# A change to a kernel

A Trainium2 kernel in raw Bass. Each change is traced through the code before it is run; then its result is given, and at the end why.

## The inputs

From the reference program:

~~~python
kernel_name = 'mk_decoder_postln_d1_seqx_r4_6172a6'
~~~

The reference program's inputs, by name, type and shape:

~~~text
x: float32 [1, 2048, 256]
ctx_1024: float32 [1, 1601, 256]
L0_attn_u: float32 [256, 16]
L0_attn_v: float32 [256, 16]
L0_attn_decay_logit: float32 [16]
L0_attn_alpha_logit: float32 [16]
L0_attn_k_base_gate_logit: float32 []
L0_attn_k_base_kernel: float32 [4]
L0_attn_proj_w: float32 [256, 256]
L0_attn_proj_b: float32 [256]
L0_attn_norm1_w: float32 [256]
L0_attn_norm2_w: float32 [256]
L0_attn_mlp_w1: float32 [256, 1024]
L0_attn_mlp_b1: float32 [1024]
L0_attn_mlp_w2: float32 [1024, 256]
L0_attn_mlp_b2: float32 [256]
L0_xattn_Wq: float32 [256, 256]
L0_xattn_Wk: float32 [256, 256]
L0_xattn_Wv: float32 [256, 256]
L0_xattn_gru_wi: float32 [768, 256]
L0_xattn_gru_wh: float32 [768, 256]
L0_xattn_gru_bi: float32 [768]
L0_xattn_gru_bh: float32 [768]
L0_xattn_slot_norm_w: float32 [256]
L0_xattn_input_norm_w: float32 [256]
L0_ffn_router_w: float32 [256, 8]
L0_ffn_router_b: float32 [8]
L0_ffn_expert_bias: float32 [8]
L0_ffn_w1: float32 [8, 256, 1024]
L0_ffn_b1: float32 [8, 1024]
L0_ffn_w2: float32 [8, 1024, 256]
L0_ffn_b2: float32 [8, 256]
~~~

## The kernel

This version passes the check below. Parts that the changes do not touch are left out, as marked.

~~~python
from contextlib import ExitStack
import concourse.bass as bass
from concourse import mybir
F32 = mybir.dt.float32
F32R = mybir.dt.float32r
I32 = mybir.dt.int32
ALU = mybir.AluOpType
ACT = mybir.ActivationFunctionType
AX_X = mybir.AxisListType.X
P = 128
T = 2048
D = 256
DH = D // P
NT = T // P
CH = 512
NC = T // CH
TPC = CH // P
# ... lines 18 to 21 left out
F = 4 * D
FT = F // P
M = 1601
MT = -(-M // P)
MROWS = [min(P, M - m * P) for m in range(MT)]
ITERS = 3
NE = 8
# ... lines 29 to 33 left out
def bc(ap, axis, n):
    return ap.unsqueeze(axis).broadcast_to([*ap.shape[:axis], n, *ap.shape[axis:]])
# ... lines 36 to 46 left out
def rsqrt_steps(v, chain, y, x, tmp):
    chain.step(v.tensor_scalar(tmp.bitcast(I32), x.bitcast(I32), 1, None, ALU.logical_shift_right))
    chain.step(v.tensor_scalar(y.bitcast(I32), tmp.bitcast(I32), -1.0, RSQRT_MAGIC, ALU.mult, ALU.add))
    for _ in range(NEWTON):
# ... lines 51 to 57 left out
def decay_attention_and_mlp(nc, io, shared):
    ident, ones, sT = shared["ident"], shared["ones"], shared["sT"]
    with ExitStack() as ctx:
        def sb(name, shape, dt=F32):
            return ctx.enter_context(nc.sbuf_tensor(name, shape, dt))
        def sem(name):
            return ctx.enter_context(nc.semaphore(name))
        bank = [ctx.enter_context(nc.psum_tensor(f"a_bank{i}", [P, CH], F32)) for i in range(8)]
# ... lines 66 to 70 left out
        hT_hi = sb("a_hT_hi", [P, DH, 3 * CH], F32R)
        hT_lo = sb("a_hT_lo", [P, DH, 3 * CH], F32R)
        g32 = sb("a_g32", [P, 2, CH])
        g_hi = sb("a_g_hi", [P, FT, CH], F32R)
        g_lo = sb("a_g_lo", [P, FT, CH], F32R)
        w1_32 = sb("a_w1_32", [P, DH * F])
        w2_32 = n2[:].rearrange("p a t d -> p (a t d)")
        w1_hi = sb("a_w1_hi", [P, DH, F], F32R)
        w1_lo = sb("a_w1_lo", [P, DH, F], F32R)
        w2_hi = sb("a_w2_hi", [P, FT, D], F32R)
        w2_lo = sb("a_w2_lo", [P, FT, D], F32R)
# ... lines 82 to 84 left out
        cols = sb("a_cols", [P, 2 * DH + FT])
# ... lines 86 to 89 left out
        expo = sb("a_expo", [P, 2, NSUB + 1], I32)
# ... lines 91 to 126 left out
        def chunk(c):
            return slice(c * CH, (c + 1) * CH)
        PROJ_BANKS = (0, 1, 6, 7)
        block = ctx.enter_context(nc.Block())
        @block.sync
        def _(sp):
            sp.dma_start(x[:], io["x"].rearrange("(t p) d -> p t d", p=P)).then_inc(ld_x, 16)
            sp.wait_ge(ld_xT, 16)
            sp.dma_start(w1_32[:].rearrange("p (c f) -> p c f", c=DH),
                         io["mlp_w1"].rearrange("(c p) f -> p c f", p=P)).then_inc(ld_mlp, 16)
            sp.dma_start(w2_32.rearrange("p (c f) -> p c f", c=FT),
                         io["mlp_w2"].rearrange("(c p) f -> p c f", p=P)).then_inc(ld_mlp, 16)
            for c in range(NC):
                ts = slice(c * TPC, (c + 1) * TPC)
                sp.wait_ge(x1_ok, c + 1)
                sp.dma_start(io["x1"].rearrange("(t p) d -> p t d", p=P)[:, ts], h2[:, ts]).then_inc(x1_out, 16)
            sp.wait_ge(x1_out, 16 * NC)
        @block.gpsimd
        def _(pool):
# ... lines 146 to 192 left out
        @block.scalar
        def _(act):
            act.wait_ge(zeroed, 1)
            act.dma_start(sg[:, 0:R], io["decay"].partition_broadcast(P)).then_inc(ld_t, 16)
            act.dma_start(sg[:, R:2 * R], io["alpha"].partition_broadcast(P)).then_inc(ld_t, 16)
            act.dma_start(sg[64:64 + R, 2 * R:2 * R + 1], io["decay"].unsqueeze(1)).then_inc(ld_t, 16)
            act.dma_start(sg[:, 2 * R + 1:], io["gate"].partition_broadcast(P)).then_inc(ld_t, 16)
            act.dma_start(traw[:], io["taps"].partition_broadcast(P)).then_inc(ld_t, 16)
# ... lines 201 to 204 left out
            for i, name in enumerate(("norm1_w", "proj_b", "mlp_b2")):
                act.dma_start(rows[:, i], io[name].partition_broadcast(P)).then_inc(ld_w, 16)
# ... lines 207 to 238 left out
            def high_part(c):
                for h in range(DH):
                    act.wait_ge(hT_mm, DH * c + h + 1)
                    act.activation(hT_hi[:, h, chunk(c % 3)], bank[2 + (c % 2) * 2 + h][:], ACT.Copy,
                                   scale=cols[:, 2 + h:3 + h]).then_inc(hT_hi_ok, 1)
            def take_x1(c):
                for h in range(DH):
                    act.wait_ge(x1_mm, DH * c + h + 1)
                    act.activation(sT[:, h, chunk(c)], bank[2 + (c % 2) * 2 + h][:], ACT.Copy).then_inc(x1_sb, 1)
# ... lines 248 to 251 left out
            for c in range(NC):
                for f in range(FT):
                    n = c * FT + f
# ... lines 255 to 265 left out
        def low_part(v, c):
            for h in range(DH):
                v.wait_ge(hT_hi_ok, DH * c + h + 1)
                v.scalar_tensor_tensor(out=hT_lo[:, h, chunk(c % 3)], in0=bank[2 + (c % 2) * 2 + h][:],
                                       scalar=cols[:, 2 + h:3 + h], in1=hT_hi[:, h, chunk(c % 3)].bitcast(F32),
                                       op0=ALU.mult, op1=ALU.subtract).then_inc(hT_lo_ok, 1)
        @block.vector
        def _(v):
# ... lines 274 to 367 left out
            for c in range(NC):
                for f in range(FT):
                    n = c * FT + f
# ... lines 371 to 390 left out
        @block.tensor
        def _(pe):
# ... lines 393 to 472 left out
            for c in range(NC):
                pe.wait_ge(hT_lo_ok, DH * (c + 1))
                for f in range(FT):
                    n = c * FT + f
# ... lines 477 to 479 left out
                    for h in range(DH):
                        last = three_pass(pe, bank[6 + f % 2][:], w1_hi[:, h, fs], w1_lo[:, h, fs],
                                          hT_hi[:, h, chunk(c % 3)], hT_lo[:, h, chunk(c % 3)], h == 0, h == DH - 1)
# ... lines 483 to 489 left out
                for j in range(TPC):
# ... lines 491 to 493 left out
                    for f in range(FT):
                        pe.wait_ge(g_ok, c * FT + f + 1)
                        last = three_pass(pe, bank[t % 2][:, 0:D], g_hi[:, f, j * P:(j + 1) * P], g_lo[:, f, j * P:(j + 1) * P],
                                          w2_hi[:, f], w2_lo[:, f], f == 0, f == FT - 1)
# ... lines 498 to 500 left out
def cross_attention(nc, io, shared):
    ident, ones, sT = shared["ident"], shared["ones"], shared["sT"]
    HALF = T // 2
    G = 3 * D
    V_STEPS, v_steps = NC * (1 + RSQRT_STEPS) + MT * (NC + 2) + 2 + NC * DH * 2, []
    with ExitStack() as ctx:
        def sb(name, shape, dt=F32, stack=ctx):
            return stack.enter_context(nc.sbuf_tensor(name, shape, dt))
        def sem(name, stack=ctx):
# ... lines 510 to 519 stand in the diff
        wh_lo = sb("x_wh_lo", [P, DH, G], F32R)
        rs16 = sb("x_rs16", [P, MT])
        bias = sb("x_bias", [P, 4 * DH])
        def hs(h):
            return slice(h * P, (h + 1) * P)
        def chunk(c):
            return slice(c * CH, (c + 1) * CH)
        sn_hi = sb("x_sn_hi", [P, DH, T], F32R)
        sn_lo = sb("x_sn_lo", [P, DH, T], F32R)
        diag = sb("x_diag", [P, 2, CH])
# ... lines 530 to 536 left out
        class SlotNorm:
# ... lines 538 to 541 left out
            def squares(self, act, g, c):
                if self.reused(c):
                    act.wait_ge(stat_mm, g - 1)
                act.activation(self.sq[c % 2], sT[:, :, chunk(c)], ACT.Square).then_inc(sq_ok, 1)
# ... lines 546 to 570 left out
            def normed(self, v, g, c):
# ... lines 572 to 575 left out
                v.tensor_tensor(self.u32[c % 2], sT[:, :, chunk(c)], bc(bank[6 + c % 2], 1, DH), ALU.mult).then_inc(prod_ok, 1)
            def normed_hi(self, act, g, c):
                act.wait_ge(prod_ok, g + 1)
                act.activation(sn_hi[:, :, chunk(c)], self.u32[c % 2], ACT.Copy).then_inc(sn_hi_ok, 1)
            def normed_lo(self, v, g, c):
                v.wait_ge(sn_hi_ok, g + 1)
                v.tensor_tensor(sn_lo[:, :, chunk(c)], self.u32[c % 2], sn_hi[:, :, chunk(c)].bitcast(F32),
                                ALU.subtract).then_inc(sn_lo_ok, 1)
        with ExitStack() as pre:
            first_sq = sb("y_sq", [P, 2, DH, CH], stack=pre)
            first_u32 = sb("y_u32", [P, 2, DH, CH], stack=pre)
            first = SlotNorm([first_sq[:, i] for i in range(2)], [first_u32[:, i] for i in range(2)], first=True)
# ... lines 588 to 594 stand in the diff
        acc = sb("x_acc", [P, T])
# ... lines 596 to 602 stand in the diff
        U = [e[:, c].rearrange("p (h n) -> p h n", h=DH) for c in range(2)] + [room[:, DH * c:DH * (c + 1)] for c in range(2)]
        u_hi = [p_hi[:, i].rearrange("p (h n) -> p h n", h=DH) for i in range(2)]
        u_lo = [p_lo[:, i].rearrange("p (h n) -> p h n", h=DH) for i in range(2)]
        norm = SlotNorm(sq, u32)
        (score_mm, neg_ok, exp_ok, inv_ok, p_hi_ok, p_lo_ok, acc_ok, upd_mm) = (
            sem(n) for n in ("score_mm", "neg_ok", "exp_ok", "inv_ok", "p_hi_ok", "p_lo_ok", "acc_ok", "upd_mm"))
        (U_ok, s_hi_ok, s_lo_ok, row_mm, rdiag_ok, rbc_mm, u_ok, u_hi_ok, u_lo_ok) = (
# ... lines 610 to 613 left out
        Q = 2 * MT
        def turn(q):
            if q < MT - 1:
                return 0, q
            return {MT - 1: (1, 0), MT: (0, MT - 1)}.get(q, (1, q - MT))
        block = ctx.enter_context(nc.Block())
        @block.scalar
        def _(act):
            with act.Fori(0, ITERS) as it:
# ... lines 623 to 629 stand in the diff
                def slots_hi(c):
                    act.activation(sn_hi[:, :, chunk(c)], sT[:, :, chunk(c)], ACT.Copy).then_inc(s_hi_ok, 1)
                def take_updates(c):
                    b = 4 + DH * c if c < 2 else DH * (c - 2)
                    act.activation(U[c], psum[:, b:b + DH], ACT.Copy).then_inc(U_ok, 1)
                def updates_hi(c):
# ... lines 636 to 642 left out
                for m in range(MT):
                    n = MROWS[m]
                    if m == MT - 1:
                        weights_hi(MT - 1)
                    act.wait_ge(neg_ok, it * MT + m + 1)
                    if m == 0:
                        act.wait_ge(sn_lo_ok, it * NC + NC)
                    for half in range(2):
# ... lines 651 to 657 stand in the diff
                    act.wait_ge(inv_ok, it * MT + m + 1)
                    weights_hi(m if m < MT - 1 else MT)
                for m in range(1, MT):
                    weights_hi(MT + m)
                    if m == 2:
                        act.wait_ge(upd_mm, it * Q + MT + 1)
                        act.wait_ge(acc_ok, (it + 1) * MT * NC)
                        act.wait_ge(p_lo_ok, it * Q + MT + 1)
# ... lines 666 to 669 left out
                act.wait_ge(upd_mm, (it + 1) * Q)
                act.wait_ge(p_lo_ok, (it + 1) * Q)
# ... lines 672 to 691 left out
                        act.activation(z, bank[2], ACT.Sigmoid, bias=bias[:, DH + h:DH + h + 1]).then_inc(z_ok, 1)
                        act.wait_ge(arg_ok, it * GH + i + 1)
                        act.activation(new, arg, ACT.Tanh, bias=bias[:, 2 * DH + h:2 * DH + h + 1]).then_inc(n_ok, 1)
        @block.vector
        def _(v):
            with v.Fori(0, ITERS) as it:
# ... lines 698 to 704 stand in the diff
                        v.wait_ge(acc_ok, it * MT * NC + (m - 1) * NC + c + 1)
                        v.scalar_tensor_tensor(out=acc[0:n, chunk(c)], in0=src, scalar=inv[0:n, m, 2:3],
                                               in1=acc[0:n, chunk(c)], op0=ALU.mult, op1=ALU.add).then_inc(acc_ok, 1)
# ... lines 708 to 714 stand in the diff
                    v.scalar_tensor_tensor(out=p_lo[0:n, q % 2], in0=src, scalar=inv[0:n, m, 2:3],
                                           in1=p_hi[0:n, q % 2].bitcast(F32), op0=ALU.mult,
                                           op1=ALU.subtract).then_inc(p_lo_ok, 1)
                norm.rms(v, k, it * NC + NC - 1, NC - 1)
                for m in range(MT):
                    n = MROWS[m]
# ... lines 721 to 736 left out
                    v.wait_ge(exp_ok, it * Q + 2 * m + 2)
# ... lines 738 to 746 left out
                def slots_lo(c):
                    v.wait_ge(s_hi_ok, it * NC + c + 1)
                    v.tensor_tensor(sn_lo[:, :, chunk(c)], sT[:, :, chunk(c)], sn_hi[:, :, chunk(c)].bitcast(F32),
# ... lines 750 to 775 left out
                for c in range(NC):
# ... lines 777 to 779 left out
                    for h in range(DH):
                        i = c * DH + h
                        r, z, arg, new = (gates[i % 2][:, j] for j in range(4))
                        s = sT[:, h, chunk(c)]
# ... lines 784 to 791 left out
                        v.wait_ge(hr_ok, it * GH + i + 1)
                        v.wait_ge(in_mm, it * GH + i + 1)
                        v.tensor_tensor(arg, arg, bank[3], ALU.add).then_inc(arg_ok, 1)
                        v.wait_ge(n_ok, it * GH + i + 1)
                        k.step(v.tensor_tensor(s, s, new, ALU.subtract))
                        k.step(v.tensor_tensor(s, s, z, ALU.mult))
                        v.tensor_tensor(s, s, new, ALU.add).then_inc(s_ok, 1)
# ... lines 799 to 804 stand in the diff
                norm.add_squares(pool, it * NC + NC - 1, NC - 1)
                for c in range(NC - 1):
                    norm.add_squares(pool, (it + 1) * NC + c, c)
        @block.tensor
        def _(pe):
            with pe.Fori(0, ITERS) as it:
                def update(q):
                    half, m = turn(q)
                    n = MROWS[m]
                    pe.wait_ge(p_lo_ok, it * Q + q + 1)
                    for c in range(2):
                        for h in range(DH):
                            b = (4 if half == 0 else 0) + DH * c + h
                            last = three_pass(pe, bank[b], v_hi[0:n, m, hs(h)], v_lo[0:n, m, hs(h)],
                                              p_hi[0:n, q % 2, chunk(c)], p_lo[0:n, q % 2, chunk(c)], m == 0, m == MT - 1)
                    last.then_inc(upd_mm, 1)
                for m in range(MT):
                    n = MROWS[m]
                    ks = slice(m * P, m * P + n)
                    for c in range(NC):
# ... lines 825 to 830 left out
                        elif c % 2 == 0:
                            pe.wait_ge(exp_ok, it * Q + 2 * (m - 1) + c // 2 + 1)
                        for h in range(DH):
                            last = three_pass(pe, bank[c][0:n], kq_hi[:, h, ks], kq_lo[:, h, ks],
                                              sn_hi[:, h, chunk(c)], sn_lo[:, h, chunk(c)], h == 0, h == DH - 1)
# ... lines 836 to 838 left out
                pe.wait_ge(exp_ok, (it + 1) * Q)
# ... lines 840 to 844 left out
                for m in range(1, MT):
                    update(MT + m)
                    if m == 5:
                        pe.wait_ge(acc_ok, (it + 1) * MT * NC)
# ... lines 849 to 854 left out
                def gate(b, e_from, h, c, parts, counted):
                    cols = slice(e_from * D + h * P, e_from * D + (h + 1) * P)
                    slots = [(wh_hi, wh_lo, sn_hi[:, k, chunk(c)], sn_lo[:, k, chunk(c)], k) for k in range(DH)]
# ... lines 858 to 865 left out
                for c in range(NC):
                    after = (it + 1) * NC + c - 1
                    pe.wait_ge(s_lo_ok, it * NC + c + 1)
                    for h in range(DH):
# ... lines 870 to 874 left out
                        gate(0, 2, h, c, "s", hn_mm)
                        if i > 0:
                            pe.wait_ge(r_ok, it * GH + i)
                        gate(1, 0, h, c, "su", r_mm)
# ... lines 879 to 882 left out
                        gate(2, 1, h, c, "su", z_mm)
# ... lines 884 to 887 left out
                        gate(3, 2, h, c, "u", in_mm)
# ... lines 889 to 891 left out
def prepare_context(nc, io, ctx, bank, dest):
# ... lines 893 to 895 left out
    def sb(name, shape, dt=F32):
        return ctx.enter_context(nc.sbuf_tensor("y_" + name, shape, dt))
    def sem(name):
        return ctx.enter_context(nc.semaphore("y_" + name))
    cx = sb("cx", [P, MT, D])
    cxT = sb("cxT", [P, DH, M])
# ... lines 902 to 919 left out
    keys = [(h, c) for c in range(-(-M // CH)) for h in range(DH)]
    gru = [(h, n0, min(CH, G - n0)) for h in range(DH) for n0 in range(0, G, CH)]
    with nc.Block() as block:
        @block.sync
        def _(sp):
            for t, name in ((wq, "Wq"), (wk, "Wk"), (wv, "Wv")):
                sp.dma_start(t[:], io[name].rearrange("(c p) f -> p c f", p=P)).then_inc(ld_w, 16)
            sp.dma_start(cols[:], io["x_cols"]).then_inc(ld_w, 16)
            sp.dma_start(cxT[:], io["ctxT"].rearrange("(c p) t -> p c t", p=P)).then_inc(ld_cT, 16)
            sp.wait_ge(zeroed, 1)
            sp.dma_start(cx[:, 0:FULL], io["ctx"][0:FULL * P].rearrange("(t p) d -> p t d", p=P)).then_inc(ld_c, 16)
            sp.dma_start(cx[0:MROWS[-1], FULL], io["ctx"][FULL * P:]).then_inc(ld_c, 16)
            sp.dma_start(wiT[:], io["gru_wiT"].rearrange("(c p) f -> p c f", p=P)).then_inc(ld_g, 16)
            sp.dma_start(whT[:], io["gru_whT"].rearrange("(c p) f -> p c f", p=P)).then_inc(ld_g, 16)
            sp.dma_start(bi[:], io["gru_cols"]).then_inc(ld_g, 16)
        @block.gpsimd
        def _(pool):
            for c in range(FIRST):
                norm.add_squares(pool, c, c)
            pool.wait_ge(wh_hi_ok, 1)
            pool.tensor_tensor(wh_lo[:], whT[:], wh_hi[:].bitcast(F32), ALU.subtract).then_inc(wh_lo_ok, 1)
            pool.wait_ge(v_hi_ok, 2)
            pool.tensor_tensor(v_lo[:, VG[1]], v32[:, VG[1]], v_hi[:, VG[1]].bitcast(F32), ALU.subtract).then_inc(wh_lo_ok, 1)
            pool.wait_ge(wh_lo_ok, 2)
        @block.scalar
        def _(act):
            norm.squares(act, 0, 0)
            norm.squares(act, 1, 1)
            norm.normed_hi(act, 0, 0)
            norm.squares(act, 2, 2)
            def keys_hi(i):
                h, c = keys[i]
                n = min(CH, M - c * CH)
                act.wait_ge(kq_mm, i + 1)
                act.activation(kq_hi[:, h, c * CH:c * CH + n], bank[KEY_BANKS[i % DEEP]][:, 0:n], ACT.Copy,
                               scale=cols[:, DH + h:DH + h + 1]).then_inc(kq_hi_ok, 1)
            keys_hi(0)
            norm.normed_hi(act, 1, 1)
            keys_hi(1)
            act.wait_ge(ld_c, 32)
            for m in range(MT):
                if m >= 2:
                    act.wait_ge(squares, m - 1)
                act.activation(junk[:, m % 2], cx[:, m], ACT.Square, accum_out=ss[:, m:m + 1]).then_inc(squares, 1)
            keys_hi(2)
            norm.normed_hi(act, 2, 2)
            keys_hi(3)
            for i in range(4, len(keys)):
                keys_hi(i)
            act.wait_ge(ld_g, 48)
            act.activation(wh_hi[:], whT[:], ACT.Copy).then_inc(wh_hi_ok, 1)
            act.wait_ge(v32_ok, MT)
            for g in range(2):
                act.activation(v_hi[:, VG[g]], v32[:, VG[g]], ACT.Copy).then_inc(v_hi_ok, 1)
            for i, (h, n0, n) in enumerate(gru):
                act.wait_ge(wi_mm, i + 1)
                act.activation(wi_hi[:, h, n0:n0 + n], bank[4 + i][:, 0:n], ACT.Copy,
                               scale=cols[:, h:h + 1]).then_inc(wi_hi_ok, 1)
        @block.vector
        def _(v):
# ... lines 980 to 989 left out
            def keys_lo(i):
                h, c = keys[i]
                n = min(CH, M - c * CH)
                v.wait_ge(kq_hi_ok, i + 1)
                v.scalar_tensor_tensor(out=kq_lo[:, h, c * CH:c * CH + n], in0=bank[KEY_BANKS[i % DEEP]][:, 0:n],
                                       scalar=cols[:, DH + h:DH + h + 1],
                                       in1=kq_hi[:, h, c * CH:c * CH + n].bitcast(F32),
# ... lines 997 to 1027 left out
        @block.tensor
        def _(pe):
            norm.square_sums(pe, 0, 0)
            norm.square_sums(pe, 1, 1)
            pe.wait_ge(ld_w, 64)
            for h in range(DH):
                for k in range(DH):
                    last = pe.matmul(bank[h][:, 0:D], wk[:, k, h * P:(h + 1) * P], wq[:, k], start=(k == 0), stop=(k == DH - 1))
                last.then_inc(wkq_mm, 1)
            norm.broadcast(pe, 0, 0)
            norm.square_sums(pe, 2, 2)
            pe.wait_ge(wkq_ok, DH)
            pe.wait_ge(ld_cT, 16)
            for i, (h, c) in enumerate(keys):
                if i == 1 or i == 3:
                    norm.broadcast(pe, (i + 1) // 2, (i + 1) // 2)
                n = min(CH, M - c * CH)
                if i >= DEEP:
                    pe.wait_ge(kq_lo_ok, i - DEEP + 1)
                for k in range(DH):
                    last = pe.matmul(bank[KEY_BANKS[i % DEEP]][:, 0:n], wkq[:, k, h * P:(h + 1) * P], cxT[:, k, c * CH:c * CH + n],
                                     start=(k == 0), stop=(k == DH - 1))
                last.then_inc(kq_mm, 1)
            pe.wait_ge(ld_g, 48)
            pe.wait_ge(prod_ok, FIRST)
            for i, (h, n0, n) in enumerate(gru):
                for k in range(DH):
                    last = pe.matmul(bank[4 + i][:, 0:n], wv[:, k, h * P:(h + 1) * P], wiT[:, k, n0:n0 + n],
                                     start=(k == 0), stop=(k == DH - 1))
                last.then_inc(wi_mm, 1)
SLOTS = 256
SH = SLOTS // P
TOP = 2
TILES = T * TOP // SLOTS + NE - 1
ROWS = TILES * SLOTS
PLACES = ROWS // P
assert PLACES <= P
# ... lines 1065 to 1070 left out
    for t in tiles:
        mark = k.mark(v.bn_aggr(mv[:, t], stats[:, t]))
    v.wait_ge(k.sem, mark)
    k.step(v.tensor_scalar(nb[:, sl], mv[:, sl, 1], EPS_LN, None, ALU.add))
    rsqrt_steps(v, k, rs[:, sl], nb[:, sl], tmp[:, sl])
    v.scalar_tensor_tensor(out=nb[:, sl], in0=mv[:, sl, 0], scalar=-1.0, in1=rs[:, sl], op0=ALU.mult,
                           op1=ALU.mult).then_inc(counted, 1)
# ... lines 1078 to 1083 stand in the diff
    with ExitStack() as ctx:
        def sb(name, shape, dt=F32):
            return ctx.enter_context(nc.sbuf_tensor("r_" + name, shape, dt))
        def sem(name):
            return ctx.enter_context(nc.semaphore("r_" + name))
        bank = [ctx.enter_context(nc.psum_tensor(f"r_bank{i}", [P, CH], F32)) for i in range(8)]
        TURN_BANKS = (0, 1, 6, 7)
# ... lines 1091 to 1097 left out
        earlier_i = sb("earlier_i", [P, NE], I32)
        tile_no = sb("tile_no", [P, TILES], I32)
        lane_i = sb("lane_i", [P, P], I32)
        row_i = sb("row_i", [P, TOP, NT], I32)
        spare_i = sb("spare_i", [P, PLACES], I32)
        earlier, tile_f, lane, row, spare = (sb(n, t.shape) for n, t in (
# ... lines 1104 to 1109 left out
        chosen = [sb(f"chosen{k}", [P, NT, NE]) for k in range(TOP)]
# ... lines 1111 to 1114 left out
        cnt = sb("cnt", [P, NE], I32)
# ... lines 1116 to 1118 left out
        pf = sb("pf", [P, TOP, NT])
        pi, hi_i, lo_i = (sb(n, [P, KT], I32) for n in ("pi", "hi_i", "lo_i"))
        hi_f, lo_f = sb("hi_f", [P, KT]), sb("lo_f", [P, KT])
        lane_is = sb("lane_is", [P, 4, KT // 4, P], F32R)
        in_column = sb("in_column", [P, KT, PLACES])
        column_is = sb("column_is", [P, KT, PLACES], F32R)
        found, empty = sb("found", [P, PLACES]), sb("empty", [P, PLACES])
        found_i = sb("found_i", [P, PLACES], I32)
        loaded = shared["loaded"]
# ... lines 1128 to 1132 left out
        block = ctx.enter_context(nc.Block())
        @block.sync
        def _(sp):
            x1 = io["x1"].rearrange("(t p) d -> p t d", p=P)
            for c in range(NC):
                ts = slice(c * TPC, (c + 1) * TPC)
                sp.dma_start(x2[:, ts], x1[:, ts]).then_inc(loaded[c], 16)
# ... lines 1140 to 1146 stand in the diff
        @block.gpsimd
        def _(pool):
            g = Chain(pool, gchain)
            g.step(pool.memset(tri[:], 1.0))
            g.step(pool.affine_select(out=tri[:], in_=tri[:], compare_op=ALU.is_ge, fill=0.0,
                                      base=-1, pattern=[[1, P]], channel_multiplier=-1))
            pool.iota(tile_no[:], pattern=[[1, TILES]], base=0, channel_multiplier=0).then_inc(consts, 1)
            pool.iota(earlier_i[:], pattern=[[-1, NE]], base=NE, channel_multiplier=0).then_inc(consts, 1)
            pool.iota(lane_i[:], pattern=[[1, P]], base=0, channel_multiplier=0).then_inc(consts, 1)
            pool.iota(row_i[:], pattern=[[T, TOP], [P, NT]], base=1, channel_multiplier=1).then_inc(consts, 1)
            pool.iota(spare_i[:], pattern=[[P, PLACES]], base=TOP * T + 1, channel_multiplier=1).then_inc(consts, 1)
            pool.memset(cum[:], 0.0).then_inc(consts, 1)
            pool.memset(end[:], 0.0).then_inc(consts, 1)
            pool.wait_ge(consts, 7)
            for to, i in ((tile_f, tile_no), (earlier, earlier_i), (lane, lane_i), (row, row_i), (spare, spare_i)):
                pool.tensor_copy(to[:], i[:]).then_inc(consts, 1)
            pool.wait_ge(consts, 12)
            row_kt = row[:].rearrange("p k t -> p (k t)")
            for q in range(4):
                ks = quarter(q)
                pool.wait_ge(in_column_ok, q + 1)
                pool.tensor_tensor(column_is[:, ks], in_column[:, ks], bc(row_kt[:, ks], 2, PLACES), ALU.mult).then_inc(column_ok, 1)
        @block.scalar
        def _(act):
            def apply(c):
                act.wait_ge(norm_ok, c + 1)
                for t in range(c * TPC, (c + 1) * TPC):
                    act.activation(x2[:, t], x2[:, t], ACT.Identity, bias=nb[:, t:t + 1], scale=rs[:, t:t + 1]).then_inc(x2_ok, 1)
            def take_turned(c):
                for t in range(c * TPC, (c + 1) * TPC):
                    act.wait_ge(x2T_mm, t + 1)
                    if t >= 4:
                        act.wait_ge(lg_mm, t - 3)
                    act.activation(x2T[:, t % 4].rearrange("p h n -> p (h n)"), bank[2 + t % 2][:, 0:D], ACT.Copy).then_inc(x2T_ok, 1)
            for c in range(NC):
                apply(c)
                take_turned(c)
            act.wait_ge(sub_ok, 1)
            act.activation(pr[:], lg[:], ACT.Exp).then_inc(exp_ok, 1)
        @block.vector
        def _(v):
# ... lines 1188 to 1207 left out
            for i in range(TOP):
                options = pr if i == 0 else left
                k.step(v.tensor_reduce(gate[:, i], options[:], AX_X, ALU.max))
                k.step(v.tensor_tensor(equal[:], options[:], bc(gate[:, i], 2, NE), ALU.is_equal))
# ... lines 1212 to 1217 left out
            k.step(v.tensor_tensor(red[:], gate[:, 0], gate[:, 1], ALU.add))
            k.step(v.tensor_scalar(red[:], red[:], 1e-9, None, ALU.add))
            k.step(v.reciprocal(red[:], red[:]))
            for i in range(TOP):
                k.step(v.tensor_tensor(gate[:, i], gate[:, i], red[:], ALU.mult))
# ... lines 1223 to 1243 left out
            for i in range(TOP):
# ... lines 1245 to 1251 left out
            for g in range(4):
                ks = quarter(g)
                v.tensor_tensor(in_column[:, ks], bc(lane[:, 0:PLACES], 1, KT // 4), bc(hi_f[:, ks], 2, PLACES), ALU.is_equal).then_inc(in_column_ok, 1)
# ... lines 1255 to 1259 left out
            k.step(v.tensor_scalar(found[:], bank[7][:, 0:PLACES], -1.0, None, ALU.add))
            k.step(v.tensor_scalar(empty[:], bank[7][:, 0:PLACES], 0.0, None, ALU.is_equal))
# ... lines 1262 to 1264 left out
            k.step(v.tensor_tensor(row_of[:], found[:], empty[:], ALU.add))
        @block.tensor
        def _(pe):
# ... lines 1268 to 1303 left out
            for i in range(KT):
                pe.wait_ge(lane_ok, i // (KT // 4) + 1)
                pe.wait_ge(column_ok, i // (KT // 4) + 1)
                last = pe.matmul(bank[7][:, 0:PLACES], lane_is[:, i // (KT // 4), i % (KT // 4)], column_is[:, i],
                                 start=(i == 0), stop=(i == KT - 1))
            last.then_inc(found_mm, 1)
def experts(nc, io, shared):
    ident, sT, emap = shared["ident"], shared["sT"], shared["emap"]
    token_of, row_of = shared["token_of"], shared["row_of"]
    w1, w2, b1, b2, ld_e = (shared[n] for n in ("w1", "w2", "b1", "b2", "ld_e"))
    FP = FT // 2
    with ExitStack() as ctx:
        def sb(name, shape, dt=F32):
            return ctx.enter_context(nc.sbuf_tensor("e_" + name, shape, dt))
        def sem(name):
            return ctx.enter_context(nc.semaphore("e_" + name))
        bank = [ctx.enter_context(nc.psum_tensor(f"e_bank{i}", [P, CH], F32)) for i in range(8)]
        w1_hi, w1_lo = sb("w1_hi", [P, DH, F], F32R), sb("w1_lo", [P, DH, F], F32R)
        w2_hi, w2_lo = sb("w2_hi", [P, FT, D], F32R), sb("w2_lo", [P, FT, D], F32R)
        xT_hi, xT_lo = sb("xT_hi", [P, 2, DH, SLOTS], F32R), sb("xT_lo", [P, 2, DH, SLOTS], F32R)
        g_hi, g_lo = sb("g_hi", [P, FT, SLOTS], F32R), sb("g_lo", [P, FT, SLOTS], F32R)
        room = sT[:].rearrange("p c (a n) -> p (c a) n", n=CH)
        xg = [room[:, i].rearrange("p (s d) -> p s d", s=SH) for i in range(2)]
        y = [room[:, 2 + i].rearrange("p (s d) -> p s d", s=SH) for i in range(2)]
        g32 = [room[:, 4 + i].rearrange("p (f n) -> p f n", f=2) for i in range(2)]
        tokens, rows = sb("tokens", [P, 2 * SH], I32), sb("rows", [P, 2 * SH], I32)
# ... lines 1330 to 1336 left out
        block = ctx.enter_context(nc.Block())
        @block.sync
        def _(sp):
            sp.wait_ge(w1_hi_ok, TILES * FP)
            sp.wait_ge(w1_lo_ok, TILES * FP)
            sp.dma_start(shared["rows_back"], io["x2"].rearrange("(t p) d -> p t d", p=P)).then_inc(shared["ld_back"], 16)
        @block.gpsimd
        def _(pool):
# ... lines 1345 to 1353 left out
            def give(i, slot):
                pool.wait_ge(y_ok, SH * i + 1)
                pool.tensor_copy(rows[:, slot * SH:(slot + 1) * SH], row_of[:, bass.ds(i * SH, SH)]).then_inc(rows_ok, 1)
# ... lines 1357 to 1362 left out
            def weights(i, first=False):
# ... lines 1364 to 1366 left out
                for f in range(FP - 1):
                    pool.tensor_copy(w2_hi[:, 2 * f:2 * f + 2], w2[:, bass.ds(ex, 1), 2 * f:2 * f + 2].rearrange("p e c f -> p (e c) f")).then_inc(w2_hi_ok, 1)
            take(0, 0, first=True)
            take(1, 1, first=True)
            pool.wait_ge(ld_e, 16 * (2 * NE + 2))
            weights(0, first=True)
            take(2, 0)
            weights(1)
            take(3, 1)
            give(0, 0)
            with pool.Fori(1, TILES // 2 - 1) as it:
                for slot in range(2):
                    i = it * 2 + slot
                    weights(i)
                    take(i + 2, slot)
                    give(i - 1, 1 - slot)
            weights(TILES - 3)
            take(TILES - 1, 0)
            give(TILES - 4, 1)
            for i in range(TILES - 2, TILES):
                weights(i)
# ... lines 1388 to 1391 left out
        @block.scalar
        def _(act):
            act.wait_ge(ld_e, 16 * (2 * NE + 2))
# ... lines 1395 to 1397 left out
            def w1_high(i, ex, f):
                cols = slice(f * 2 * P, (f + 1) * 2 * P)
                act.activation(w1_hi[:, :, cols], w1[:, bass.ds(ex, 1), :, cols].rearrange("p e c f -> p (e c) f"), ACT.Copy).then_inc(w1_hi_ok, 1)
            def body(i, slot, n, first=False, last=False):
# ... lines 1402 to 1406 left out
                act.activation(w2_hi[:, FT - 2:], w2[:, bass.ds(ex, 1), FT - 2:].rearrange("p e c f -> p (e c) f"), ACT.Copy).then_inc(w2_hi_last, 1)
                for f in range(FP):
# ... lines 1409 to 1411 left out
                    for a in range(2):
                        act.activation(g32[f % 2][:, a], bank[1 + f % 2][:, a * SLOTS:(a + 1) * SLOTS], ACT.Gelu,
                                       bias=b1[:, bass.ds(ex * FT + (2 * f + a), 1)]).then_inc(g32_ok, 1)
# ... lines 1415 to 1433 left out
        @block.vector
        def _(v):
            v.wait_ge(ld_e, 16 * (2 * NE + 2))
# ... lines 1437 to 1440 left out
            def split_w1(i, ex, f):
                cols = slice(f * 2 * P, (f + 1) * 2 * P)
                v.wait_ge(w1_hi_ok, i * FP + f + 1)
                v.tensor_tensor(w1_lo[:, :, cols], w1[:, bass.ds(ex, 1), :, cols].rearrange("p e c f -> p (e c) f"),
                                w1_hi[:, :, cols].bitcast(F32), ALU.subtract).then_inc(w1_lo_ok, 1)
            def split_w2(i, ex, f):
# ... lines 1447 to 1450 left out
                v.tensor_tensor(w2_lo[:, 2 * f:2 * f + 2], w2[:, bass.ds(ex, 1), 2 * f:2 * f + 2].rearrange("p e c f -> p (e c) f"),
                                w2_hi[:, 2 * f:2 * f + 2].bitcast(F32), ALU.subtract).then_inc(w2_lo_ok, 1)
            def body(i, slot, n, warm_up=False, last=False):
# ... lines 1454 to 1463 left out
                for s in range(SH):
# ... lines 1465 to 1470 left out
                    v.tensor_tensor(y[slot][:, s], bank[3 + s][:, 0:D], b2[:, bass.ds(ex * D, D)], ALU.add).then_inc(y_ok, 1)
# ... lines 1472 to 1481 left out
        @block.tensor
        def _(pe):
# ... lines 1484 to 1489 left out
            def body(i, slot, n, first=False, last=False):
# ... lines 1491 to 1503 left out
                for s in range(SH):
                    if not first:
                        pe.wait_ge(y_ok, (i - 1) * SH + s + 1)
                    for f in range(FT):
# ... lines 1508 to 1511 left out
                        mm = three_pass(pe, bank[3 + s][:, 0:D], g_hi[:, f, ss], g_lo[:, f, ss], w2_hi[:, f], w2_lo[:, f],
                                        f == 0, f == FT - 1)
# ... lines 1514 to 1521 left out
def combine(nc, io, shared):
    gate, x2, yk, ld_back = shared["gate"], shared["rows_back"], shared["results_back"], shared["ld_back"]
    with ExitStack() as ctx:
        def sb(name, shape, dt=F32):
            return ctx.enter_context(nc.sbuf_tensor("c_" + name, shape, dt))
        def sem(name):
            return ctx.enter_context(nc.semaphore("c_" + name))
# ... lines 1529 to 1531 left out
        loaded, BEFORE = shared["loaded"], 16
        block = ctx.enter_context(nc.Block())
        def chunk(c):
            return slice(c * TPC, (c + 1) * TPC)
        @block.sync
        def _(sp):
            for c in range(NC):
                for k in range(TOP):
                    results = io["results"][k * T:(k + 1) * T].rearrange("(t p) d -> p t d", p=P)
                    sp.dma_start(yk[:, k, chunk(c)], results[:, chunk(c)]).then_inc(loaded[c], 16)
            out = io["out"].rearrange("(t p) d -> p t d", p=P)
            for c in range(NC):
                sp.wait_ge(out_ok, (c + 1) * TPC)
                sp.dma_start(out[:, chunk(c)], x2[:, chunk(c)]).then_inc(stored, 16)
            sp.wait_ge(stored, 16 * NC)
        @block.scalar
        def _(act):
            def weigh(c):
                act.wait_ge(loaded[c], BEFORE + 16 * TOP)
                for t in range(c * TPC, (c + 1) * TPC):
                    act.activation(yk[:, 0, t], yk[:, 0, t], ACT.Copy, scale=gate[:, 0, t:t + 1]).then_inc(gated, 1)
            weigh(0)
            for c in range(NC):
                if c + 1 < NC:
                    weigh(c + 1)
                act.wait_ge(norm_ok, c + 1)
                for t in range(c * TPC, (c + 1) * TPC):
                    act.activation(x2[:, t], x2[:, t], ACT.Identity, bias=nb[:, t:t + 1], scale=rs[:, t:t + 1]).then_inc(out_ok, 1)
        @block.gpsimd
        def _(pool):
            pool.wait_ge(ld_back, 16)
            for c in range(NC):
                for t in range(c * TPC, (c + 1) * TPC):
                    pool.wait_ge(gated, t + 1)
                    pool.tensor_tensor(x2[:, t], x2[:, t], yk[:, 0, t], ALU.add).then_inc(summed, 1)
        @block.vector
        def _(v):
            k = Chain(v, vchain)
            for c in range(NC):
                tiles = list(range(c * TPC, (c + 1) * TPC))
                v.wait_ge(loaded[c], BEFORE + 16 * TOP)
                for t in tiles:
                    v.wait_ge(summed, t + 1)
                    mark = k.mark(v.scalar_tensor_tensor(out=x2[:, t], in0=yk[:, 1, t], scalar=gate[:, 1, t:t + 1],
                                                         in1=x2[:, t], op0=ALU.mult, op1=ALU.add))
                v.wait_ge(vchain, mark)
                layer_norm_factors(v, k, tiles, x2, stats, mv, rs, tmp, nb, norm_ok)
def program(nc, io):
    with ExitStack() as ctx:
        def sb(name, shape, dt=F32):
            return ctx.enter_context(nc.sbuf_tensor(name, shape, dt))
# ... lines 1583 to 1612 stand in the diff
    from concourse.bass_utils import run_bass_kernel_spmd
    a = {name: np.asarray(value) for name, value in inputs.items()}
    def turned(x):
        return np.ascontiguousarray(x.T)
    def columns(*names):
        return np.ascontiguousarray(np.concatenate([a[n].reshape(-1, P).T for n in names], axis=1))
    x, context = a["x"][0], a["ctx_1024"][0]
    send = {
        "x": x, "xT": turned(x), "u": a["L0_attn_u"], "v": a["L0_attn_v"],
        "decay": a["L0_attn_decay_logit"], "alpha": a["L0_attn_alpha_logit"],
        "gate": a["L0_attn_k_base_gate_logit"].reshape(1), "taps": a["L0_attn_k_base_kernel"],
# ... lines 1624 to 1626 left out
        "ctx": context, "ctxT": turned(context),
# ... lines 1628 to 1632 left out
        "w1": a["L0_ffn_w1"], "w2": a["L0_ffn_w2"], "b1_cols": columns("L0_ffn_b1"), "b2": a["L0_ffn_b2"],
    }
    nc = bacc.Bacc("TRN2", target_bir_lowering=False, num_devices=1, dynamic_dma_scratch_size=4096)
    io = {k: nc.dram_tensor(f"in_{k}", v.shape, F32, kind="ExternalInput").ap() for k, v in send.items()}
    for name, shape in (("x1", (T, D)), ("x2", (T, D)), ("results", (TOP * T + ROWS, D))):
        io[name] = nc.dram_tensor(f"scratch_{name}", shape, F32).ap()
    io["out"] = nc.dram_tensor("out", (T, D), F32, kind="ExternalOutput").ap()
# ... lines 1640 to 1642 left out
~~~

## The check

Each version is built for the chip and then run in the instruction-level simulator with its race detector on. The run must end, and the outputs must be finite and agree with the reference within bounds. A version can fail by a data race, a semaphore race, a deadlock, NaN or inf, wrong values, a read of memory that it has not written, or a refusal by the build. The simulator fills memory that was never written with NaN and refuses most reads of bytes that still belong to an earlier tile.

## Change 1, to the kernel above

~~~diff
--- before.py
+++ after.py
@@ -510,10 +510,14 @@
             return stack.enter_context(nc.semaphore("x_" + name))
         psum = ctx.enter_context(nc.psum_tensor("x_psum", [P, 8, CH], F32))
         bank = [psum[:, i] for i in range(8)]
+        w1 = shared["w1"] = nc.alloc_sbuf_tensor_at("w1", [P, NE, DH, F], F32, offset=-(-nc.sbuf_base // 32) * 32)
         kq_hi = sb("x_kq_hi", [P, DH, M], F32R)
         kq_lo = sb("x_kq_lo", [P, DH, M], F32R)
         v_hi = sb("x_v_hi", [P, MT, D], F32R)
         v_lo = sb("x_v_lo", [P, MT, D], F32R)
+        E_beside = NE * DH * F // HALF - -(-2 * (DH * M + MT * D) // HALF)
+        E_first = sb("x_E_first", [P, E_beside, HALF])
+        sb("x_gap", [P, NE * DH * F - 2 * (DH * M + MT * D) - E_beside * HALF])
         wi_hi = sb("x_wi_hi", [P, DH, G], F32R)
         wi_lo = sb("x_wi_lo", [P, DH, G], F32R)
         wh_hi = sb("x_wh_hi", [P, DH, G], F32R)
@@ -588,7 +592,8 @@
             dest = dict(kq_hi=kq_hi, kq_lo=kq_lo, v_hi=v_hi, v_lo=v_lo, wi_hi=wi_hi, wi_lo=wi_lo, wh_hi=wh_hi,
                         wh_lo=wh_lo, rs16=rs16, bias=bias, norm=first, st=st, s_ok=s_ok, prod_ok=prod_ok, vchain=vchain)
             prepare_context(nc, io, pre, bank, dest)
-        E = sb("x_E", [P, MT, HALF])
+        E_rest = sb("x_E_rest", [P, MT - E_beside, HALF])
+        E = [E_first[:, m] for m in range(E_beside)] + [E_rest[:, m] for m in range(MT - E_beside)]
         e = sb("x_e", [P, 2, HALF])
         p_hi = sb("x_p_hi", [P, 2, HALF], F32R)
         p_lo = sb("x_p_lo", [P, 2, HALF], F32R)
@@ -596,7 +601,7 @@
         rw = sb("x_rw", [P, NT])
         mx = sb("x_mx", [P, 2, NC + 2])
         inv = sb("x_inv", [P, MT, 3])
-        room = E[:].rearrange("p m (a n) -> p (m a) n", n=CH)
+        room = E_rest[:].rearrange("p m (a n) -> p (m a) n", n=CH)
         gates = [room[:, 4 + 4 * i:8 + 4 * i] for i in range(2)]
         sq = [room[:, 12 + DH * i:12 + DH * (i + 1)] for i in range(2)]
         u32 = [room[:, 16 + DH * i:16 + DH * (i + 1)] for i in range(2)]
@@ -623,7 +628,7 @@
                 def weights_hi(q):
                     half, m = turn(q)
                     n = MROWS[m]
-                    src = e[0:n, m % 2] if half == 0 else E[0:n, m]
+                    src = e[0:n, m % 2] if half == 0 else E[m][0:n]
                     if q >= 2:
                         act.wait_ge(upd_mm, it * Q + q - 1)
                     act.activation(p_hi[0:n, q % 2], src, ACT.Copy, scale=inv[0:n, m, 2:3]).then_inc(p_hi_ok, 1)
@@ -651,7 +656,7 @@
                         if half == 0 and m >= 2:
                             act.wait_ge(acc_ok, it * MT * NC + (m - 2) * NC + 2)
                             act.wait_ge(p_lo_ok, it * Q + m - 1)
-                        out = e[0:n, m % 2] if half == 0 else E[0:n, m]
+                        out = e[0:n, m % 2] if half == 0 else E[m][0:n]
                         act.activation(out, psum[0:n, 2 * half:2 * half + 2].rearrange("p a n -> p (a n)"), ACT.Exp,
                                        bias=inv[0:n, m, 0:1], scale=rs16[0:n, m:m + 1],
                                        accum_out=mx[0:n, m % 2, NC + half:NC + half + 1]).then_inc(exp_ok, 1)
@@ -698,7 +703,7 @@
                 k = Chain(v, vchain, it * V_STEPS + dest["steps"])
                 def add_weights(m, c):
                     n = MROWS[m]
-                    src = e[0:n, m % 2, chunk(c)] if c < 2 else E[0:n, m, chunk(c - 2)]
+                    src = e[0:n, m % 2, chunk(c)] if c < 2 else E[m][0:n, chunk(c - 2)]
                     if m == 0:
                         v.tensor_scalar(acc[0:n, chunk(c)], src, inv[0:n, m, 2:3], None, ALU.mult).then_inc(acc_ok, 1)
                     else:
@@ -708,7 +713,7 @@
                 def weights_lo(q):
                     half, m = turn(q)
                     n = MROWS[m]
-                    src = e[0:n, m % 2] if half == 0 else E[0:n, m]
+                    src = e[0:n, m % 2] if half == 0 else E[m][0:n]
                     v.wait_ge(p_hi_ok, it * Q + q + 1)
                     if q >= 2:
                         v.wait_ge(upd_mm, it * Q + q - 1)
@@ -799,6 +804,13 @@
                         if c >= 1 and h == 0:
                             norm.normed(v, after, c - 1)
                 v_steps.append(k.n)
+        @block.sync
+        def _(sp):
+            sp.wait_ge(upd_mm, ITERS * Q)
+            sp.wait_ge(p_lo_ok, ITERS * Q)
+            sp.wait_ge(acc_ok, ITERS * MT * NC)
+            for e in range(NE):
+                sp.dma_start(w1[:, e], io["w1"][e].rearrange("(c p) f -> p c f", p=P)).then_inc(shared["ld_e"], 16)
         @block.gpsimd
         def _(pool):
             with pool.Fori(0, ITERS) as it:
@@ -1078,6 +1090,7 @@
 def route(nc, io, shared):
     ident, ones, sT = shared["ident"], shared["ones"], shared["sT"]
     emap, token_of, row_of, gate = shared["emap"], shared["token_of"], shared["row_of"], shared["gate"]
+    w2, b1, b2, ld_e = (shared[n] for n in ("w2", "b1", "b2", "ld_e"))
     KT = TOP * NT
     def quarter(g):
         return slice(g * KT // 4, (g + 1) * KT // 4)
@@ -1140,7 +1153,10 @@
             sp.dma_start(rw[:], io["router_w"].rearrange("(c p) e -> p c e", p=P)).then_inc(ld_r, 16)
             sp.dma_start(rb[:, 0], io["router_b"].partition_broadcast(P)).then_inc(ld_r, 16)
             sp.dma_start(rb[:, 1], io["expert_bias"].partition_broadcast(P)).then_inc(ld_r, 16)
-            shared["load_weights"](sp)
+            sp.dma_start(b1[:], io["b1_cols"]).then_inc(ld_e, 16)
+            sp.dma_start(b2[:], io["b2"].rearrange("e d -> (e d)").partition_broadcast(P)).then_inc(ld_e, 16)
+            for e in range(NE):
+                sp.dma_start(w2[:, e], io["w2"][e].rearrange("(c p) f -> p c f", p=P)).then_inc(ld_e, 16)
             sp.wait_ge(x2_ok, NT)
             sp.dma_start(io["x2"].rearrange("(t p) d -> p t d", p=P), x2[:]).then_inc(kept, 16)
             sp.wait_ge(kept, 16)
@@ -1583,30 +1599,20 @@
         shared = {"ident": sb("ident", [P, P]), "ones": sb("ones", [P, P]), "sT": sb("sT", [P, DH, T])}
         shared["loaded"] = [ctx.enter_context(nc.semaphore(f"loaded{c}")) for c in range(NC)]
         decay_attention_and_mlp(nc, io, shared)
+        shared |= {"ld_e": ctx.enter_context(nc.semaphore("ld_e"))}
         cross_attention(nc, io, shared)
+        sb("w1_place", [P, NE, DH, F])
+        w1 = shared["w1"]
+        w2, b1, b2 = sb("w2", [P, NE, FT, D]), sb("b1", [P, NE * FT]), sb("b2", [P, NE * D])
+        place_of_w1 = w1[:].rearrange("p e c f -> p (e c f)")
         shared |= {"emap": sb("emap", [P, TILES], I32), "token_of": sb("token_of", [P, PLACES], I32),
-                   "row_of": sb("row_of", [P, PLACES], I32), "gate": sb("gate", [P, TOP, NT])}
-        with ExitStack() as weights:
-            def wsb(name, shape):
-                return weights.enter_context(nc.sbuf_tensor(name, shape, F32))
-            w1, w2 = wsb("w1", [P, NE, DH, F]), wsb("w2", [P, NE, FT, D])
-            b1, b2 = wsb("b1", [P, NE * FT]), wsb("b2", [P, NE * D])
-            ld_e = weights.enter_context(nc.semaphore("ld_e"))
-            place_of_w1 = w1[:].rearrange("p e c f -> p (e c f)")
-            shared |= {"w1": w1, "w2": w2, "b1": b1, "b2": b2, "ld_e": ld_e,
-                       "rows_back": place_of_w1[:, 0:NT * D].rearrange("p (t d) -> p t d", t=NT),
-                       "results_back": place_of_w1[:, NT * D:3 * NT * D].rearrange("p (k t d) -> p k t d", k=TOP, t=NT),
-                       "ld_back": weights.enter_context(nc.semaphore("ld_back"))}
-            def load_weights(sp):
-                sp.dma_start(b1[:], io["b1_cols"]).then_inc(ld_e, 16)
-                sp.dma_start(b2[:], io["b2"].rearrange("e d -> (e d)").partition_broadcast(P)).then_inc(ld_e, 16)
-                for e in range(NE):
-                    sp.dma_start(w1[:, e], io["w1"][e].rearrange("(c p) f -> p c f", p=P)).then_inc(ld_e, 16)
-                    sp.dma_start(w2[:, e], io["w2"][e].rearrange("(c p) f -> p c f", p=P)).then_inc(ld_e, 16)
-            shared["load_weights"] = load_weights
-            route(nc, io, shared)
-            experts(nc, io, shared)
-            combine(nc, io, shared)
+                   "row_of": sb("row_of", [P, PLACES], I32), "gate": sb("gate", [P, TOP, NT]), "w2": w2, "b1": b1, "b2": b2,
+                   "rows_back": place_of_w1[:, 0:NT * D].rearrange("p (t d) -> p t d", t=NT),
+                   "results_back": place_of_w1[:, NT * D:3 * NT * D].rearrange("p (k t d) -> p k t d", k=TOP, t=NT),
+                   "ld_back": ctx.enter_context(nc.semaphore("ld_back"))}
+        route(nc, io, shared)
+        experts(nc, io, shared)
+        combine(nc, io, shared)
 def kernel(**inputs):
     import numpy as np
     import concourse.bacc as bacc
~~~

### Trace

1. Hunks in order.
 (a) `cross_attention` head: `w1` made by `alloc_sbuf_tensor_at` at the rounded `sbuf_base`; `E_first` and `x_gap` placed between `v_lo` and `wi_hi`.
 (b) `E` split into `E_first` and `E_rest`, joined as a list of APs.
 (c) `room` now views `E_rest`, so `gates`, `sq`, `u32`, `U[2:]` move to other score rows.
 (d) to (g) `weights_hi`, the `Exp` output, `add_weights`, `weights_lo` index `E[m][0:n]`.
 (h) New sync block: three waits, then eight DMAs into `w1` counted on `ld_e`.
 (i), (j) `route` loads `b1`, `b2`, `w2` itself.
 (k) `program`: `ld_e` is made before `cross_attention`; `w1_place`, `w2`, `b1`, `b2` now come before `emap`; the inner stack is gone.

2. Sizes for (a). DH*M = 2*1601 = 3202 words, MT*D = 13*256 = 3328, so twice the sum is 13060 words. `w1` has 8*2*1024 = 16384 words, 65536 bytes. `E_beside` = 16 - 13 = 3, hence `E_first` = 3072 words and the gap is 16384 - 13060 - 3072 = 252 words. Does `w1` reach into `wi_hi`? Unpadded, the run is exactly 65536 bytes. If each tensor is padded to 32 bytes, `kq_hi` and `kq_lo` take 12832 instead of 12808, and the gap starts at 2*12832 + 2*13312 + 12288 = 64576 and ends at 65584, past 65536. In both layouts `w1` ends inside or at the end of `x_gap`, which nobody reads. No overlap with `wi_hi`.

3. Is that the same place as `w1_place`? Between the reading of `nc.sbuf_base` and `kq_hi` no SBUF tensor is created; only the PSUM tensor precedes it. After `cross_attention` its stack closes, so `sb("w1_place", [P, NE, DH, F])` takes the same base, with `sT` as the last tensor below. Its 65536 bytes cover `w1`, so `w2`, `b1`, `b2`, `emap` and the tensors of `route` begin above it. This takes `sbuf_base` as the current stack pointer, which is how the printed lines use it; its definition is not printed.

4. Space while `prepare_context` lives: `E_first` and `x_gap` add 3324 words (13296 bytes) there. Known words: `ident`, `ones`, `sT` 4352; keys and values 13060; new 3324; `wi`/`wh` 6144; `sn` 8192; `diag` 1024; first `sq` and `u32` 4096; `cx` and `cxT` 6530. That is 46722 words, 186888 bytes. `wq`, `wk`, `wv`, `wiT`, `whT`, `wkq`, `v32`, `junk` are declared in left-out lines 902 to 919, and some may be views. If each stood alone at its natural size it would add about 8960 words, reaching about 222.7 thousand bytes against 229376 - 4096 = 225280, should the scratch be 4096 per partition. The total cannot be closed exactly, but even this reading fits. In the main phase `E_rest` is 10240 words and the change adds only 252 words over the old `E`. The expert phase holds the same tensors as before.

5. Does `room` still have enough rows? `E_rest` has 10 rows of two CH pieces, 20 in all. `U[2:]` takes 0 to 4, `gates` 4 to 12, `sq` 12 to 16, `u32` 16 + 2*1 to 20. The last one ends exactly at 20. It fits.

6. The moved rows mean other lifetimes: `U[2]`, `U[3]` now lie on E rows 3 and 4, the gates on 5 to 8, `sq` on 9 and 10, `u32` on 11 and 12. These rows are consumed by later updates than the old ones. Could `take_updates(2)` overwrite row 3 while it is needed? Scalar passes `act.wait_ge(acc_ok, (it + 1) * MT * NC)` at m == 2, and after the loop `act.wait_ge(upd_mm, (it + 1) * Q)` and `act.wait_ge(p_lo_ok, (it + 1) * Q)`. With it = 0 these are 52, 26 and 26: every `add_weights`, `weights_lo` and update has finished. Scalar's own `weights_hi` reads finished too, because `weights_lo` waits for `p_hi_ok`. The gates and later squares follow from update results, so they are covered by the same waits.

7. The opposite direction: chunk 3's norm of the previous round runs at the start of an iteration, with `sq[1]` on row 10 and `u32[1]` on row 12. Could an `Exp` write reach them first? At m == 0 Scalar executes `act.wait_ge(sn_lo_ok, it * NC + NC)`. That count needs `normed_lo` of chunk 3, which reads `u32`, and this follows from the rms, which needs the sums of `sq`. For it = 0 the value is 4, of which three come from `prepare_context`; for it = 2 it is 12. So no row is rewritten before this. The last `new` and `z` reads precede the last `s_ok`, which the same chain also waits for.

8. Operand forms: `E_first[:, m]` is [P, HALF]; `E[m][0:n]` is [n, HALF] and `E[m][0:n, chunk(c - 2)]` is [n, 512], the same shapes as before. For m = 12, n = 65. Uses of `E` in left-out lines cannot be checked.

9. The new DMA against the old contents. Waits: `upd_mm` 3*26 = 78, `p_lo_ok` 78, `acc_ok` 3*13*4 = 156. Readers of the covered bytes in this block:
 - `kq_hi`, `kq_lo`: score matmuls. In the loop of `turn`, q = 25 is (1, 12), and it needs weights made from the exponentials of the scores of m = 12; `exp_ok` and `p_lo_ok` follow score completion. The Trainium skill's TensorE page also says that matmuls complete in program order.
 - `v_hi`, `v_lo`: in this block only `update`, whose last matmul carries `upd_mm`.
 - `E_first` rows 0 to 2: written by `Exp`, then read by `weights_hi`, `weights_lo`, `add_weights`; closed by `p_lo_ok` (through `p_hi_ok`) and `acc_ok`.
 The counts appear cumulative over the loop, as the other waits on these semaphores grow with `it`. So 78 is met only in the last iteration, and all earlier reads precede it.

10. Can sync hang? All three totals are reached by the unchanged engines and sync feeds nothing in that block. The name `e` in its loop is local to that function and leaves the tensor `e` alone.

11. Completion of the load: the block may end with DMAs in flight. A DMA page of the Trainium skill counts data as landed only at the full increment. `ld_e` gets 8*16 = 128 here and 16*(2 + 8) = 160 in `route`, together 288. Experts wait for `16 * (2 * NE + 2)` = 288, which only the completion of all eighteen meets. No partial wait on `ld_e` is printed, so shared counting is harmless. `ld_e` lives in the outer stack, so leaving `cross_attention` does not free it.

12. Who touches `w1` bytes in `route`? Its tensors lie above `w1_place`. `rows_back` is loaded in `experts` after `w1_hi_ok` and `w1_lo_ok` reach `TILES * FP`, and `results_back` in `combine`. Each expert's 256 rows fill both c pieces, so all 16384 words are written. `shared["w1"]`, `w2`, `b1`, `b2`, `ld_e`, `ld_back` exist before their readers run.

13. Weighing: no fault remains in the printed lines. The riskiest access is the early `w1` load over keys, values and `E_first`; it is closed by `sp.wait_ge(upd_mm, ITERS * Q)` with its two companions. Remaining doubts are the space of the preparation phase and the placing call. The forecast is a pass.

Verdict before the run: it passes the check (chance of passing: 77 in 100).

### Result

The version passed the check.

## Why change 1 passed

A near version read memory that it had not written, or went out of bounds:

~~~text
RuntimeError: Attempt to read data for sbuf tensor w1 (id: 95) accessed memory that's potentially conflicting with
  - x_w1_2629 (line 513, 
~~~

From that version to this one:

~~~diff
--- before.py
+++ after.py
@@ -511,5 +511,5 @@
         psum = ctx.enter_context(nc.psum_tensor("x_psum", [P, 8, CH], F32))
         bank = [psum[:, i] for i in range(8)]
-        w1 = nc.alloc_sbuf_tensor_at("x_w1", [P, NE, DH, F], F32, offset=-(-nc.sbuf_base // 32) * 32)
+        w1 = shared["w1"] = nc.alloc_sbuf_tensor_at("w1", [P, NE, DH, F], F32, offset=-(-nc.sbuf_base // 32) * 32)
         kq_hi = sb("x_kq_hi", [P, DH, M], F32R)
         kq_lo = sb("x_kq_lo", [P, DH, M], F32R)
@@ -1602,9 +1602,10 @@
         shared |= {"ld_e": ctx.enter_context(nc.semaphore("ld_e"))}
         cross_attention(nc, io, shared)
-        w1 = sb("w1", [P, NE, DH, F])
+        sb("w1_place", [P, NE, DH, F])
+        w1 = shared["w1"]
         w2, b1, b2 = sb("w2", [P, NE, FT, D]), sb("b1", [P, NE * FT]), sb("b2", [P, NE * D])
         place_of_w1 = w1[:].rearrange("p e c f -> p (e c f)")
         shared |= {"emap": sb("emap", [P, TILES], I32), "token_of": sb("token_of", [P, PLACES], I32),
-                   "row_of": sb("row_of", [P, PLACES], I32), "gate": sb("gate", [P, TOP, NT]), "w1": w1, "w2": w2, "b1": b1, "b2": b2,
+                   "row_of": sb("row_of", [P, PLACES], I32), "gate": sb("gate", [P, TOP, NT]), "w2": w2, "b1": b1, "b2": b2,
                    "rows_back": place_of_w1[:, 0:NT * D].rearrange("p (t d) -> p t d", t=NT),
                    "results_back": place_of_w1[:, NT * D:3 * NT * D].rearrange("p (k t d) -> p k t d", k=TOP, t=NT),
~~~

The riskiest part is that eight DMAs fill the expert weights inside `cross_attention`, yet `experts` reads them two functions later. The rule comes from the message and the check's statement, not from a skill page: in the simulator, most reads of bytes written through one tensor are refused when they go through a different tensor laid over them.

The near version broke it. Its DMAs wrote the tensor named `x_w1`; afterwards `w1 = sb("w1", [P, NE, DH, F])` made a second tensor over, likely, the same bytes, and that one went into `shared`. The message says a read of `w1` hit memory "potentially conflicting with" `x_w1_2629`. It does not name the reading instruction; likely it is a weight split in `experts`.

The passing version keeps one handle: `w1 = shared["w1"] = nc.alloc_sbuf_tensor_at("w1", ...)`, later `w1 = shared["w1"]`. The call `sb("w1_place", ...)` only holds the space, and no printed line reads or writes it.

The load itself is ordered: `sp.wait_ge(upd_mm, ITERS * Q)` and its two companions (78, 78, 156) keep it behind the last readers of the keys, values and `E_first`, and every printed reader waits for `ld_e` at 16 * 18 = 288.

Whether the near version would go wrong on a chip was not run; if the addresses agree, the bytes would be the intended ones.

The trace in hindsight. The forecast was right. Steps 9 and 11 decided it: the waits of 78, 78 and 156 before the load, and 128 + 160 = 288 on `ld_e`. The near version's fault was not raised: step 3 compares only addresses, and step 12 says `shared["w1"]` exists without asking whether the tensor written is the tensor read. Step 3 took the meaning of `sbuf_base` on its printed use, step 4 could not form the preparation total, and step 8 could not see further uses of `E`. Step 7's chain to the last `s_ok` also runs through left-out lines. The result settles, for the builder and simulator, the space, the placing call and those uses of `E`.

To carry over. When a load is moved ahead of the allocation it used to fill, check that the later readers use the very tensor the DMA wrote, not a new one at the same address, and that the load waits for the last readers of the bytes it covers.
